# A change to a kernel

A Trainium2 kernel in raw Bass. Each change is traced through the code before it is run; then its result is given, and at the end why.

## The inputs

From the reference program:

~~~python
kernel_name = 'mk_flamingo_gated_d2_seqx_r4_f5c8e8'
~~~

The reference program's inputs, by name, type and shape:

~~~text
x: float32 [4, 512, 256]
ctx_1024: float32 [4, 512, 256]
mask_BxS2_bk1: bool [4, 512]
mask_SxS2_fk1: float32 [512, 512]
g_xattn: float32 [2]
g_ffn: float32 [2]
L0_xattn_relative_bias: float32 [1, 16, 512, 512]
L0_xattn_Wq: float32 [256, 256]
L0_xattn_bq: float32 [256]
L0_xattn_Wk: float32 [256, 256]
L0_xattn_bk: float32 [256]
L0_xattn_Wv: float32 [256, 256]
L0_xattn_bv: float32 [256]
L0_xattn_Wo: float32 [256, 256]
L0_xattn_bo: float32 [256]
L0_ffn_Wp1: float32 [256, 128]
L0_ffn_bp1: float32 [128]
L0_ffn_Wp2: float32 [128, 8]
L0_ffn_bp2: float32 [8]
L0_ffn_W1: float32 [8, 256, 512]
L0_ffn_b1: float32 [8, 512]
L0_ffn_W2: float32 [8, 512, 256]
L0_ffn_b2: float32 [8, 256]
L0_ffn_Wo: float32 [256, 256]
L0_ffn_bo: float32 [256]
L1_xattn_Wq: float32 [256, 256]
L1_xattn_bq: float32 [256]
L1_xattn_Wk: float32 [256, 256]
L1_xattn_bk: float32 [256]
L1_xattn_Wv: float32 [256, 256]
L1_xattn_bv: float32 [256]
L1_xattn_Wo: float32 [256, 256]
L1_xattn_bo: float32 [256]
L1_ffn_gate_w: float32 [8, 256]
L1_ffn_experts_gate_up: float32 [8, 704, 256]
L1_ffn_experts_down: float32 [8, 256, 352]
L1_ffn_shared_gate_w: float32 [704, 256]
L1_ffn_shared_up_w: float32 [704, 256]
L1_ffn_shared_down_w: float32 [256, 704]
L1_ffn_shared_expert_gate_w: float32 [1, 256]
~~~

## The kernel

This version passes the check below. Parts that the changes do not touch are left out, as marked.

~~~python
from contextlib import ExitStack
import concourse.bass as bass
from concourse import mybir
ALU = mybir.AluOpType
ACT = mybir.ActivationFunctionType
F32 = mybir.dt.float32
BF16 = mybir.dt.bfloat16
U32 = mybir.dt.uint32
U8 = mybir.dt.uint8
I32 = mybir.dt.int32
P = 128
HP = P // 2
B, S, D = 4, 512, 256
H, DH = 16, 16
N = B * S
DC = D // P
TT = N // P
QT = S // P
E0, F0, NAV = 8, 512, 128
E1, I1, SI = 8, 352, 704
GW = P // B
HG = 4
VW = 32
SCALE = 1.0 / DH ** 0.5
# ... lines 25 to 33 stand in the diff
SLOT_TILES = -(-(2 * TT + E1 - 1) // 4) * 4
USED_TILES = 2 * TT + E1 - 1
LAST_STEP = USED_TILES - (SLOT_TILES - 4)
TAIL = SI - 5 * P
UP_COLS = 5 * P + 2 * TAIL
SHARED_COLS = [[(0, 0, 0, I1), (I1, 1, 0, 3 * P - I1), (UP_COLS, 0, I1, I1), (UP_COLS + I1, 1, I1, 3 * P - I1)],
# ... lines 40 to 46 left out
def load_context(eng, w, a, layer, ld):
    L = f"L{layer}_xattn_"
    eng.dma_start(w.qk[:, 1, :, :], a[L + "Wk"].rearrange("(c p) n -> p c n", p=P)).then_inc(ld.k, 16)
    eng.dma_start(w.bqk[:, 1, :], a[L + "bk"]).then_inc(ld.k, 16)
    for b in range(B):
        eng.dma_start(w.cT[:, :, b * S:(b + 1) * S],
                      a["ctxT"].rearrange("(c p) n -> p c n", p=P)[:, :, b * S:(b + 1) * S]).then_inc(ld.ctx[b], 16)
def load_rest(eng, sb, w, at, a, layer, ld):
    L = f"L{layer}_xattn_"
    if layer == 0:
        eng.dma_start(w.m8[:, :], a["keymask"]).then_inc(ld.mask, 16)
        eng.dma_start(sb.rawg[:, 0:2], a["g_xattn"].partition_broadcast(P)).then_inc(ld.gates, 16)
        eng.dma_start(sb.rawg[:, 2:4], a["g_ffn"].partition_broadcast(P)).then_inc(ld.gates, 16)
    eng.dma_start(w.bqk[:, 0, :], a[L + "bq"]).then_inc(ld.q, 16)
    eng.dma_start(w.bv[:, :], a[L + "bv"].partition_broadcast(P)).then_inc(ld.v, 16)
    if layer == 0:
        for b in range(B):
            eng.dma_start(sb.x[:, QT * b:QT * (b + 1), :], a["x"][b].rearrange("(t p) d -> p t d", p=P)
                          ).then_inc(ld.x[b], 16)
    eng.dma_start(w.v[:, :, :], a[L + "Wv"].rearrange("(c p) n -> p c n", p=P)).then_inc(ld.v, 16)
    eng.dma_start(w.qk[:, 0, :, :], a[L + "Wq"].rearrange("(c p) n -> p c n", p=P)).then_inc(ld.q, 16)
    eng.dma_start(w.bo[:, :], a[L + "bo"].partition_broadcast(P)).then_inc(ld.o, 16)
    eng.dma_start(w.o[:, :, :], a[L + "Wo"].rearrange("(c p) n -> p c n", p=P)).then_inc(ld.o, 16)
    if layer == 0:
        for j in range(2):
            load_bias(eng, at, a["bias"], 0, j)
    else:
        eng.dma_start(at.bias[:, 0, :, :], a["mask"].rearrange("(t p) k -> p t k", p=P)).then_inc(ld.mask, 16)
def load_bias(eng, at, bias_dram, hg, j):
    src = bias_dram.rearrange("(g j) (t p) k -> g j p t k", j=HG, p=P)
# ... lines 77 to 92 stand in the diff
    consts, gates_ready, q_scaled = sem(tag + "consts"), sem(tag + "gates_ready"), sem(tag + "q_scaled")
    stats_done, mv_done, var_ready = sem(tag + "stats_done"), sem(tag + "mv_done"), sem(tag + "var_ready")
    std_ready, rstd_ready = sem(tag + "std_ready"), sem(tag + "rstd_ready")
    norm_done, turned, xT_kept = sem(tag + "norm_done"), sem(tag + "turned"), sem(tag + "xT_kept")
    proj_done, head_done = sem(tag + "proj_done"), sem(tag + "head_done")
    rest_done, mid_done, low_done = sem(tag + "rest_done"), sem(tag + "mid_done"), sem(tag + "low_done")
    stored = [sem(tag + f"stored{i}") for i in range(PARTS)]
    NK = DC * B
    at.stored, at.loaded_ahead = stored, 1
    at.next_stored = [(stored[DC], 48), (stored[(NK + 1) % PARTS], 48 * ((NK + 1) // PARTS + 1))]
# ... lines 103 to 105 left out
    def place(n):
# ... lines 107 to 109 left out
    def part_rows(n, part):
        which, mo, b = place(n)
        return dram.qk[which, mo * H // 2:(mo + 1) * H // 2, part if which else 2 - part, :, b * S:(b + 1) * S]
    with nc.Block() as block:
        @block.sync
        def _(sp):
            if layer == 0:
                load_rest(sp, sb, w, at, a, layer, ld)
                sp.wait_ge(mask_kept, 1)
                sp.dma_start(dram.keymask, w.mf[:, :]).then_inc(mask_stored, 16)
            for n in range(NT):
                if n == NK + B:
                    sp.wait_ge(stored[0], 48 * (NK // PARTS + 1))
                    if layer == 0:
                        sp.wait_ge(mask_stored, 16)
                        sp.wait_ge(consts, 3)
                    load_qk(sp, at, dram, layer == 0, 0, 0)
                sp.wait_ge(mid_done, n + 1)
                sp.dma_start(part_rows(n, 1), sb.parts[:, n % PARTS, 1, :]).then_inc(stored[n % PARTS], 16)
                sp.wait_ge(low_done, n + 1)
                sp.dma_start(part_rows(n, 2), sb.parts[:, n % PARTS, 2, :]).then_inc(stored[n % PARTS], 16)
            sp.wait_ge(ld.o, 32)
        @block.gpsimd
        def _(pool):
            if layer == 0:
                nc.gpsimd.memset(sb.ident[:, :], 0.0).then_inc(consts, 1)
                pool.wait_ge(consts, 1)
# ... lines 137 to 143 stand in the diff
            nc.gpsimd.memset(at.vq[:, :, :, :, :], 0.0).then_inc(consts, 1)
            pool.wait_ge(consts, 4)
            nc.gpsimd.memset(at.vq[:, :, :, :, DH:DH + 1], 1.0).then_inc(consts, 1)
            pool.wait_ge(consts, 5)
            for n in range(NT):
                pool.wait_ge(mid_done, n + 1)
                if n >= PARTS:
                    pool.wait_ge(stored[n % PARTS], 48 * (n // PARTS))
                nc.gpsimd.tensor_tensor(sb.parts[:, n % PARTS, 2, :], sb.rest[:, n % 4, :], sb.parts[:, n % PARTS, 1, :],
                                        ALU.subtract).then_inc(low_done, 1)
        @block.tensor
        def _(pe):
# ... lines 156 to 167 left out
            def turn(g):
# ... lines 169 to 179 left out
                last.then_inc(turned, 1)
            def project(n):
                which, mo, b = place(n)
                if which == 0:
# ... lines 184 to 188 left out
                src = w.cT if which else sb.xT
                for c in range(DC):
                    last = nc.tensor.matmul(sb.ps[:, n % 4, :], w.qk[:, which, c, mo * P:(mo + 1) * P],
                                            src[:, c, b * S:(b + 1) * S], start=(c == 0), stop=(c == DC - 1))
# ... lines 193 to 198 left out
            pe.wait_ge(consts, 2)
# ... lines 200 to 211 left out
        def _(act):
            if layer == 0:
# ... lines 214 to 216 left out
                act.wait_ge(consts, 2)
            nc.scalar.activation(sb.warm[:, 0:1], sb.ident[:, 0:1], ACT.Sqrt)
            def head(n):
                which, mo, b = place(n)
                act.wait_ge(proj_done, n + 1)
                if n >= PARTS:
                    act.wait_ge(stored[n % PARTS], 48 * (n // PARTS))
                nc.scalar.activation(sb.parts[:, n % PARTS, 0, :], sb.ps[:, n % 4, :], ACT.Identity,
                                     bias=w.bqk[:, which, mo:mo + 1]).then_inc(head_done, 1)
                act.wait_ge(head_done, n + 1)
                act.dma_start(part_rows(n, 0), sb.parts[:, n % PARTS, 0, :]).then_inc(stored[n % PARTS], 16)
            def keep_x(g):
                act.wait_ge(turned, g + 1)
# ... lines 230 to 244 left out
            for n in range(NK + 2, NT):
                head(n)
                if layer == 0 and n == NT - 1:
                    load_bias(act, at, a["bias"], 0, 2)
            nc.scalar.activation(sb.warm[:, 1:2], sb.ident[:, 0:1], ACT.Exp)
        @block.vector
        def _(dve):
            def cut_parts(n):
                which, mo, b = place(n)
# ... lines 254 to 256 left out
                nc.vector.scalar_tensor_tensor(sb.rest[:, n % 4, :], sb.ps[:, n % 4, :], w.bqk[:, which, mo:mo + 1],
                                               sb.parts[:, n % PARTS, 0, :], ALU.add, ALU.subtract).then_inc(rest_done, 1)
                dve.wait_ge(rest_done, n + 1)
                if n >= PARTS:
                    dve.wait_ge(stored[n % PARTS], 48 * (n // PARTS))
                nc.vector.tensor_copy(sb.parts[:, n % PARTS, 1, :], sb.rest[:, n % 4, :]).then_inc(mid_done, 1)
            def keep_v(v):
                dve.wait_ge(v_done, v + 1)
                nc.vector.tensor_tensor(
                    sb.v[:, 2 * v:2 * v + 2, :], sb.ps[:, 4 + v % 4, :].rearrange("p (a d) -> p a d", a=2),
                    w.bv[:, :].unsqueeze(1).to_broadcast([P, 2, D]), ALU.add).then_inc(v_copied, 1)
# ... lines 268 to 272 left out
            def normalise(b):
                for t in range(QT * b, QT * b + QT):
                    nc.vector.tensor_scalar(sb.tok[:, t, 0:D], sb.x[:, t, :], sb.mv[:, t, 0:1], sb.rstd[:, t:t + 1],
                                            ALU.subtract, ALU.mult).then_inc(norm_done, 1)
# ... lines 277 to 287 left out
            nc.vector.tensor_scalar(sb.rstd[:, :], sb.mv[:, :, 1], EPS, None, ALU.add).then_inc(var_ready, 1)
            if layer == 0:
                dve.wait_ge(ld.mask, 16)
                nc.vector.tensor_scalar(w.mf[:, :], w.m8[:, :].bitcast(U8), 1.0, -NEG, ALU.subtract, ALU.mult).then_inc(mask_kept, 1)
# ... lines 292 to 295 left out
            nc.vector.tensor_scalar(w.qk[:, 0, :, :], w.qk[:, 0, :, :], SCALE, None, ALU.mult).then_inc(q_scaled, 1)
# ... lines 297 to 313 left out
            if layer == 1:
                dve.wait_ge(ld.mask, 16)
                nc.vector.tensor_scalar(at.bias[:, 0, :, :], at.bias[:, 0, :, :], MASK_C, None, ALU.mult)
            dve.wait_ge(ld.o, 32)
            nc.vector.tensor_scalar(w.bo[:, :], w.bo[:, :], sb.gates[:, layer:layer + 1], None, ALU.mult)
            for v in range(NV // 2, NV):
# ... lines 320 to 327 stand in the diff
    less_max = sem(tag + "less_max")
    pool_less_max = sem(tag + "pool_less_max")
    turned = sem(tag + "turned")
    exp0, exp1 = sem(tag + "exp0"), sem(tag + "exp1")
    v_ready = sem(tag + "v_ready")
    av_done = sem(tag + "av_done")
    out_kept = sem(tag + "out_kept")
# ... lines 335 to 341 stand in the diff
        for hg in range(GROUPS):
# ... lines 343 to 363 stand in the diff
        @block.sync
        def _(sp):
            def zero_slots(hg):
                sp.wait_ge(at.zeros_ready, 2)
                rows = slice(hg * SLOT_TILES // GROUPS, (hg + 1) * SLOT_TILES // GROUPS)
                dst = dram.xs.rearrange("(r p) d -> p r d", p=P)[:, rows, :]
                sp.dma_start(dst[:, :, 0:D], sb.zeros[:, :].unsqueeze(1).to_broadcast([P, SLOT_TILES // GROUPS, D])
                             ).then_inc(zeroed, 16)
                sp.dma_start(dst[:, :, D:DW], sb.spare[:, rows, :].bitcast(F32)).then_inc(zeroed, 16)
            def body(hg, first, last):
                for parts_stored, count in at.next_stored if first else ():
                    sp.wait_ge(parts_stored, count)
                for b in range(at.loaded_ahead if first else 1, B):
                    sp.wait_ge(scores_done, (hg * 4 + b) * 16 + 16)
                    load_qk(sp, at, dram, per_head_bias, hg, b)
                    for i in range(PARTS) if first and b == 1 else ():
                        sp.wait_ge(at.stored[i], STORED)
                    if zeroed is not None and b == 2:
                        zero_slots(hg)
                if not last:
# ... lines 384 to 408 stand in the diff
                    for qt in range(QT):
                        for r in range(2):
                            rows, col = slice(r * HP, (r + 1) * HP), (kt % 2 * QT + qt) * HP
                            last = nc.tensor.transpose(sb.ps[:, 2 + kt // 2 * 2 + r, col:col + HP],
                                                       at.s[m % 4][rows, qt, kt * P:(kt + 1) * P],
                                                       sb.ident[rows, rows])
                    if kt % 2 == 1:
                        last.then_inc(turned, 1)
            def values(hg, b, kt):
                pe.wait_ge(exp1 if kt >= 2 else exp0, hg * M + HG * b + HG + 1)
# ... lines 419 to 421 left out
                for j in range(HG):
# ... lines 423 to 428 left out
            def turn_out(hg, b):
                pe.wait_ge(out_kept, hg * B + b + 2)
                place = out_place[hg * B + b]
                pe.wait_ge(*ring[place - 3])
                for qt in range(QT):
# ... lines 434 to 454 stand in the diff
                        values(hg, B - 1, kt)
                    turn_out(hg, B - 1)
            groups(pe, body)
        @block.vector
# ... lines 459 to 477 stand in the diff
                dve.wait_ge(out_turned, hg * B + b + 2)
                dve.wait_ge(out_done, hg * B + b + 1)
                nc.vector.reciprocal(at.rsum[:, :, :], turned_out(hg, b)[:, :, :, DH]).then_inc(sums_ready, 1)
            def normalise(hg, b):
                dve.wait_ge(sums_ready, hg * B + b + 1)
                dst = sb.tok[:, b * QT:(b + 1) * QT, 0:D].rearrange("p t (g f) -> p g t f", g=GROUPS)
                nc.vector.tensor_tensor(
# ... lines 485 to 503 stand in the diff
                    invert_sums(hg, B - 1)
                    normalise(hg, B - 1)
            groups(dve, body)
        @block.scalar
        def _(act):
# ... lines 509 to 519 stand in the diff
                nc.scalar.activation(at.pT[:, slot(m // HG, m % HG), 2 * half:2 * half + 2, :],
                                     sb.ps[:, 2 + 2 * half:4 + 2 * half, :], ACT.Exp).then_inc(done, 1)
            def keep_out(hg, b):
                act.wait_ge(av_done, hg * B + b + 1 + 2)
                act.wait_ge(out_turned, hg * B + b + 1)
# ... lines 525 to 531 stand in the diff
                for m in range(M):
                    b, j = m // HG, m % HG
# ... lines 534 to 544 stand in the diff
        @block.gpsimd
        def _(pool):
# ... lines 547 to 572 stand in the diff
    bias_added, proj_done, added = sem(tag + "bias_added"), sem(tag + "proj_done"), sem(tag + "added")
    stats_done, mv_done, var_ready = sem(tag + "stats_done"), sem(tag + "mv_done"), sem(tag + "var_ready")
    std_ready, rstd_ready = sem(tag + "std_ready"), sem(tag + "rstd_ready")
    norm_done, turned, xT_kept = sem(tag + "norm_done"), sem(tag + "turned"), sem(tag + "xT_kept")
    router_loaded = sem(tag + "router_loaded")
    gw_padded, gated, gate_kept = sem(tag + "gw_padded"), sem(tag + "gated"), sem(tag + "gate_kept")
# ... lines 579 to 582 left out
    with nc.Block() as block:
        @block.sync
        def _(sp):
# ... lines 586 to 588 left out
        def _(pe):
# ... lines 590 to 599 left out
            def turn_normed(g):
# ... lines 601 to 605 left out
                turn(g, 2 * (g % 2)).then_inc(turned, 1)
# ... lines 607 to 653 left out
        def _(pool):
            nc.gpsimd.memset(m.gw[:, :, E1 + 1:GW], 0.0).then_inc(gw_padded, 1)
            for g in range(QT):
                xs = tile_of(sb.x, g)
                nc.gpsimd.tensor_tensor(xs, xs, w.bo[:, :].unsqueeze(1).to_broadcast([P, B, D]),
                                        ALU.add).then_inc(bias_added, 1)
        @block.scalar
        def _(act):
# ... lines 662 to 670 left out
            def keep_normed(g):
                act.wait_ge(turned, g + 1)
# ... lines 673 to 688 left out
        def _(dve):
            def add(g):
                dve.wait_ge(bias_added, g + 1)
                for v in range(2):
                    dve.wait_ge(proj_done, 2 * g + v + 1)
                    xs = tile_of(sb.x, g)[:, 2 * v:2 * v + 2, :]
                    nc.vector.scalar_tensor_tensor(xs, sb.ps[:, 4 + 2 * (g % 2) + v, :].rearrange("p (a d) -> p a d", a=2), w.gate, xs,
                                                   ALU.mult, ALU.add).then_inc(added, 1)
            def statistics(g):
# ... lines 698 to 705 left out
                nc.vector.tensor_scalar(sb.rstd[:, B * g:B * (g + 1)], sb.mv[:, B * g:B * (g + 1), 1], EPS, None,
                                        ALU.add).then_inc(var_ready, 1)
            def normalise(g):
# ... lines 709 to 712 left out
                for b in range(B):
                    k = B * g + b
                    nc.vector.tensor_scalar(tile_of(sb.tok, g)[:, b, 0:D], tile_of(sb.x, g)[:, b, :], sb.mv[:, k, 0:1],
                                            sb.rstd[:, k:k + 1], ALU.subtract, ALU.mult).then_inc(norm_done, 1)
# ... lines 717 to 722 left out
def middle_phase(nc, sem, sb, w, at, a, dram, f, ld, stored, cleared, tag):
    turned, kept = sem(tag + "turned"), sem(tag + "kept")
# ... lines 725 to 734 left out
    hid_scaled, hid_added, consts = sem(tag + "hid_scaled"), sem(tag + "hid_added"), sem(tag + "consts")
# ... lines 736 to 743 left out
        after = [key[2 * b], key[2 * b + 1]] + (query[b - 1] if b else []) + (query[b] if b == B - 1 else [])
# ... lines 745 to 758 left out
    def part_rows(use, part):
        which, b, mo = use
        slot = part if which == "k" else 2 - part
        return dram.qk[1 if which == "k" else 0, mo * H // 2:(mo + 1) * H // 2, slot, :, b * S:(b + 1) * S]
    def bias_of(use):
        which = 1 if use[0] == "k" else 0
        return w.bqk[:, which, use[2]:use[2] + 1]
    with nc.Block() as block:
        @block.sync
        def _(sp):
# ... lines 769 to 773 left out
            L = "L1_xattn_"
            sp.dma_start(w.v[:, :, :], a[L + "Wv"].rearrange("(c p) n -> p c n", p=P)).then_inc(ld.v, 16)
            sp.dma_start(w.bv[:, :], a[L + "bv"].partition_broadcast(P)).then_inc(ld.v, 16)
            for b in range(B):
                sp.dma_start(w.cT[:, :, b * S:(b + 1) * S],
                             a["ctxT"].rearrange("(c p) n -> p c n", p=P)[:, :, b * S:(b + 1) * S]).then_inc(ld.ctx[b], 16)
            sp.dma_start(f.wo[:, :, :], a["L0_ffn_Wo"].rearrange("(c p) n -> p c n", p=P)).then_inc(rest_loaded, 16)
            for which, name, loaded in ((1, "k", ld.k), (0, "q", ld.q)):
                sp.dma_start(w.qk[:, which, :, :], a[L + "W" + name].rearrange("(c p) n -> p c n", p=P)).then_inc(loaded, 16)
                sp.dma_start(w.bqk[:, which, :], a[L + "b" + name]).then_inc(loaded, 16)
# ... lines 784 to 789 left out
            def store(m):
                slot = sb.parts[:, m % PARTS, :, :]
                sp.wait_ge(mid_done, m + 1)
                sp.dma_start(part_rows(cuts[m], 1), slot[:, 1, :]).then_inc(stored[m % PARTS], 16)
                sp.wait_ge(low_done, m + 1)
                sp.dma_start(part_rows(cuts[m], 2), slot[:, 2, :]).then_inc(stored[m % PARTS], 16)
# ... lines 796 to 803 left out
            sp.dma_start(at.bias[:, 0, :, :], a["mask"].rearrange("(t p) k -> p t k", p=P)).then_inc(ld.mask, 16)
# ... lines 805 to 808 left out
            for m in range(2, len(cuts)):
                for b in range(2):
                    if m == cuts.index(query[b][0]) + 4:
                        for use in (key[2 * b], query[b][0]):
                            k = cuts.index(use)
                            sp.wait_ge(stored[k % PARTS], 48 * (k // PARTS + 1))
# ... lines 815 to 818 left out
        def _(pool):
# ... lines 820 to 849 left out
        def _(pe):
# ... lines 851 to 908 left out
            def project(use):
                take_u(use)
                which, b, mo = use
# ... lines 912 to 917 left out
                src = w.cT if which == "k" else sb.xT
# ... lines 919 to 994 left out
        def _(act):
# ... lines 996 to 999 left out
            def root(k):
                rows = slice(QT * (k % B), QT * (k % B + 1))
# ... lines 1002 to 1006 left out
            def gelu(b, mo):
# ... lines 1008 to 1010 left out
                nc.scalar.activation(f.h[:, b % 2, mo, :], sb.ps[:, u_bank(ups[b][mo]), :], ACT.Gelu,
                                     bias=f.b1[:, b % 2, mo:mo + 1]).then_inc(gelu_done, 1)
            def head(use):
# ... lines 1014 to 1017 left out
                nc.scalar.activation(sb.parts[:, m % PARTS, 0, :], sb.ps[:, u_bank(use), :], ACT.Identity,
                                     bias=bias_of(use)).then_inc(head_done, 1)
# ... lines 1020 to 1058 left out
        def _(dve):
# ... lines 1060 to 1175 left out
    for dst, src in ((f.w1, args["L0_ffn_W1"]), (f.w2, args["L0_ffn_W2"])):
        sp.dma_start(dst[:, b % 2, :, :], src[bass.ds(e, 1), :, :].rearrange("e (c p) f -> (e p) c f", p=P)
                     ).then_inc(routed[b % 2], 16)
    for dst, src in ((f.b1, args["L0_ffn_b1"]), (f.b2, args["L0_ffn_b2"])):
        sp.dma_start(dst[:, b % 2, :], src[bass.ds(e, 1), :, :].rearrange("e p c -> (e p) c")
                     ).then_inc(routed[b % 2], 16)
def mixture_phase(nc, sem, sb, m, args, scr, zeroed, out):
# ... lines 1183 to 1208 left out
    out_done = sem("out_done")
# ... lines 1210 to 1221 left out
    def tiles(eng, body):
# ... lines 1223 to 1228 left out
    with nc.Block() as block:
        @block.sync
        def _(sp):
# ... lines 1232 to 1262 left out
        def _(pool):
# ... lines 1264 to 1322 left out
            for b in range(B):
                pool.wait_ge(y_loaded[b], 16 * 2)
                rows = slice(QT * b, QT * (b + 1))
# ... lines 1326 to 1328 left out
        def _(pe):
# ... lines 1330 to 1437 left out
        def _(act):
# ... lines 1439 to 1443 left out
            def shared_silu(blocks):
                for half, b in blocks:
                    for i in range(SC):
# ... lines 1447 to 1450 left out
                        src = slice(0, TAIL) if joint(half, i) else slice(0, P)
# ... lines 1452 to 1480 left out
        def _(dve):
# ... lines 1482 to 1490 left out
            def gating():
# ... lines 1492 to 1516 left out
                nc.vector.tensor_tensor(m.hot[:, 2, :, :], m.hot[:, 0, :, :], m.hot[:, 1, :, :], ALU.add).then_inc(hot_ready, 1)
# ... lines 1518 to 1552 left out
            def shared_prod(half, b, ready=0):
                for i in range(SC):
                    k, g, rows = shared_tile(half, b, i), half * B + b, shared_rows(half, i)
# ... lines 1556 to 1559 left out
                    nc.vector.tensor_tensor(hidden(half, b, i)[rows], m.g[rows, k % 2, :],
                                            sb.ps[rows, bank, :], ALU.mult).then_inc(s_prod, 1)
                    if i < ready:
                        expert_add(i)
            def shared_add(half, b):
                for q in range(QT):
                    t = b * QT + q
                    dve.wait_ge(s_down, half * TT + t + 1)
                    nc.vector.scalar_tensor_tensor(sb.x[:, t, :], sb.ps[:, down_bank(half, b, q), 0:D], m.w[:, 2, t:t + 1],
                                                   sb.x[:, t, :], ALU.mult, ALU.add).then_inc(x_added, 1)
            def expert_add(b):
                dve.wait_ge(x_added, b * QT + QT)
                dve.wait_ge(y_summed, b + 1)
                rows = slice(QT * b, QT * (b + 1))
                nc.vector.tensor_tensor(sb.x[:, rows, :], sb.x[:, rows, :], m.yg[1][:, rows, :],
                                        ALU.add).then_inc(y_added, 1)
# ... lines 1576 to 1594 left out
            def body(it, first, last):
                for u in range(step_tiles(last)):
# ... lines 1597 to 1599 left out
                    elif not first:
# ... lines 1601 to 1603 left out
            tiles(dve, body)
# ... lines 1605 to 1616 left out
def build(nc, a, out):
    ctx = ExitStack()
    with ctx:
        names = [0]
        layer_sems, used = [ctx.enter_context(ExitStack())], []
        def sem(name):
            used.append(layer_sems[0].enter_context(nc.semaphore(name)))
            return used[-1]
        def buffers(stack):
            def made(name, shape, dt):
                names[0] += 1
                return stack.enter_context(nc.sbuf_tensor(f"{name}_{names[0]}", shape, dt))
            return made
        def dram(name, shape, dt):
            return nc.dram_tensor(name, shape, dt, kind="Internal").ap()
        sb, buf = Names(), buffers(ctx)
        sb.x = buf("x", [P, TT, D], F32)
        sb.tok = buf("tok", [P, TT, DW], F32)
        sb.xT = buf("xT", [P, DC, N], F32)
        sb.ident = buf("ident", [P, P], F32)
        sb.stats = buf("stats", [P, TT, 6], F32)
        sb.mv = buf("mv", [P, TT, 2], F32)
        sb.std = buf("std", [P, TT], F32)
        sb.rstd = buf("rstd", [P, TT], F32)
        sb.gates = buf("gates", [P, 4], F32)
        sb.rawg = buf("rawg", [P, 4], F32)
        sb.gate03 = buf("gate03", [P, 1], F32)
        sb.warm = buf("warm", [P, 2], F32)
        sb.zeros = buf("zeros", [P, D], F32)
        sb.spare = buf("spare", [P, SLOT_TILES, DW - D], I32)
        sb.ps = ctx.enter_context(nc.psum_tensor("ps", [P, 8, 512], F32))
# ... lines 1648 to 1651 left out
        scratch.keymask = dram("keymask_scratch", [B, S], BF16)
        scratch.xs = dram("slots_in", [SLOT_TILES * P, DW], F32)
        scratch.ys = dram("slots_out", [2 * N + SLOT_TILES * P, D], F32)
        scratch.qk = [dram(f"qk_scratch{i}", [2, H, 3, DH, N], BF16) for i in range(2)]
        def input_loads(layer):
            ld, made = Names(), lambda name: ctx.enter_context(nc.semaphore(f"L{layer}_{name}_loaded"))
            ld.k, ld.v, ld.q, ld.o, ld.mask, ld.gates = [made(s) for s in ("k", "v", "q", "o", "mask", "gates")]
            ld.x, ld.ctx = [made(f"x{b}") for b in range(B)], [made(f"ctx{b}") for b in range(B)]
            return ld
# ... lines 1661 to 1668 stand in the diff
            aw.v = made("v", [P, DC, D], F32)
            aw.bqk = made("bqk", [P, 2, DC], F32)
            aw.bv = made("bv", [P, D], F32)
            aw.cT = made("cT", [P, DC, N], F32)
            sb.rest = made("rest", [P, 4, S], F32)
            sb.parts = made("parts", [P, PARTS, 3, S], BF16)
            aw.m8 = made("m8", [B, S // 4], U32)
            aw.mf = made("mf", [B, S], BF16)
        mem, pm, at = ExitStack(), ExitStack(), Names()
# ... lines 1678 to 1680 left out
        for layer in range(2):
            if layer == 0:
                at.qk_loaded = [sem(f"qk_loaded{i}") for i in range(2)]
            at.bias_loaded = [sem(f"bias_loaded{j}") for j in range(HG)]
            dr = Names()
            dr.qk, dr.keymask, dr.xs = scratch.qk[layer], scratch.keymask, scratch.xs
# ... lines 1687 to 1689 left out
            with ExitStack() as am:
                buf = buffers(am)
                s01 = buf("s", [P, 2, QT, S], F32)
                at.s = [s01[:, i, :, :] for i in range(2)] + [
                    sb.xT[:, i, :].rearrange("p (t k) -> p t k", t=QT) for i in range(2)]
                at.pT = buf("pT", [P, 2 * HG - 1, QT, S], F32)
                at.oT = buf("oT", [P, S], F32)
                at.nmax = buf("nmax", [P, 4, QT], F32)
                at.rsum = buf("rsum", [P, QT, HG], F32)
                zeroed = sem("zeroed") if layer == 1 else None
                attention_phase(nc, sem, sb, at, dr, a["bias"] if layer == 0 else None, zeroed, f"a{layer}_")
# ... lines 1701 to 1707 left out
            with ExitStack() as fm:
                if layer == 0:
# ... lines 1710 to 1724 left out
                    f.h = buf("h", [P, 2, F0 // P, S], F32)
                    f.rT = buf("rT", [P, DC, S], F32)
# ... lines 1727 to 1729 left out
                    next_dr.qk = scratch.qk[1]
                    stored = [ctx.enter_context(nc.semaphore(f"L1_stored{i}")) for i in range(PARTS)]
                    at.qk_loaded = [ctx.enter_context(nc.semaphore(f"L1_qk_loaded{i}")) for i in range(2)]
# ... lines 1733 to 1735 left out
                    middle_phase(nc, sem, sb, aw, at, a, next_dr, f, ld, stored, cleared, "m_")
                    first_layer.close()
                    at.stored, at.loaded_ahead, at.next_stored = stored, 2, []
# ... lines 1739 to 1760 left out
                    m.tiles = buf("tiles", [P, E1], F32)
# ... lines 1762 to 1790 left out
    for half in range(2):
# ... lines 1792 to 1794 left out
    for place, h, src, n in SHARED_COLS[half]:
# ... lines 1796 to 1798 left out
    for chunk, row, h, src, n in SHARED_ROWS[half]:
# ... lines 1800 to 1843 left out
~~~

## The check

Each version is built for the chip and then run in the instruction-level simulator with its race detector on. The run must end, and the outputs must be finite and agree with the reference within bounds. A version can fail by a data race, a semaphore race, a deadlock, NaN or inf, wrong values, a read of memory that it has not written, or a refusal by the build. The simulator fills memory that was never written with NaN and refuses most reads of bytes that still belong to an earlier tile.

## Change 1, to the kernel above

~~~diff
--- before.py
+++ after.py
@@ -25,9 +25,11 @@
 DW = D + 4
 EPS = 1e-5
 NEG = -1.0e30
+ACT_FIRST, ACT_PLAIN, ACT_EXTRA, EXTRA_HEAD = (0, 1), (0,), (0, 2), 2
 MASK_C = -1000000000.0
-RUNS = [(0, 3), (3, 2), (5, 1)]
-KS = DH * 6
+PASSES = 2
+RUNS = [(0, 0, 3), (1, 0, 2), (1, 2 * DH, 1)]
+KS = 2 * DH
 PARTS = 8
 STORED = 48 * (4 * B // PARTS)
 EARLY = 2
@@ -77,16 +79,19 @@
     eng.dma_start(at.bias[:, j, :, :], src[bass.ds(hg, 1), j, :, :, :].rearrange("g p t k -> (g p) t k")
                   ).then_inc(at.bias_loaded[j], 16)
 def load_qk(eng, at, dram, per_head_bias, hg, b):
-    for start, count in RUNS:
-        rows = slice(start * DH, (start + count) * DH)
-        for which, dst, first in ((0, at.qs, 3 - count), (1, at.ks, 0)):
-            src = dram.qk[which, :, first:first + count, :, b * S:(b + 1) * S].rearrange(
-                "(g j) s d t -> g (s d) j t", j=HG)
-            eng.dma_start(dst[rows, b % 2, :, :], src[bass.ds(hg, 1)].rearrange("g p j t -> (g p) j t")
-                          ).then_inc(at.qk_loaded[b % 2], 16)
-    if per_head_bias:
-        eng.dma_start(at.ks[KS:KS + 1, b % 2, :, :],
-                      dram.keymask[b:b + 1, :].unsqueeze(1).to_broadcast([1, HG, S])
+    for pas, row, count in RUNS:
+        row += 1 if per_head_bias and row == KS else 0
+        for half in range(2):
+            rows = slice(half * HP + row, half * HP + row + count * DH)
+            for which, dst, first in ((0, at.qs, 3 - count), (1, at.ks, 0)):
+                src = dram.qk[which, :, first:first + count, :, b * S:(b + 1) * S].rearrange(
+                    "(g j h) s d t -> g h (s d) j t", j=HG // 2, h=2)
+                eng.dma_start(dst[rows, b % 2, pas, :, :],
+                              src[bass.ds(hg, 1), half].rearrange("g p j t -> (g p) j t")
+                              ).then_inc(at.qk_loaded[b % 2], 16)
+    for half in range(2 if per_head_bias else 0):
+        eng.dma_start(at.ks[half * HP + KS:half * HP + KS + 1, b % 2, PASSES - 1, :, :],
+                      dram.keymask[b:b + 1, :].unsqueeze(1).to_broadcast([1, HG // 2, S])
                       ).then_inc(at.qk_loaded[b % 2], 16)
 def projection_phase(nc, sem, sb, w, at, a, dram, layer, ld, tag):
     mask_kept, mask_stored = sem(tag + "mask_kept"), sem(tag + "mask_stored")
@@ -137,7 +142,10 @@
                 nc.gpsimd.affine_select(out=sb.ident[:, :], in_=sb.ident[:, :], compare_op=ALU.not_equal, fill=1.0,
                                         base=0, pattern=[[-1, P]], channel_multiplier=1).then_inc(consts, 1)
                 pool.wait_ge(consts, 2)
-                nc.gpsimd.memset(at.qs[KS:KS + 1, :, :, :], 1.0).then_inc(consts, 1)
+                for half in range(2):
+                    ones = at.qs[half * HP + KS:half * HP + KS + 1, :, PASSES - 1, :, :]
+                    fill = nc.gpsimd.memset(ones, 1.0)
+                fill.then_inc(consts, 1)
                 pool.wait_ge(consts, 3)
             else:
                 pool.nop().then_inc(consts, 3)
@@ -320,8 +328,8 @@
                 keep_v(v)
 def attention_phase(nc, sem, sb, at, dram, bias_dram, zeroed, tag):
     per_head_bias = bias_dram is not None
-    K = KS + 1 if per_head_bias else KS
-    LOADS = 2 * len(RUNS) + (1 if per_head_bias else 0)
+    KEPT = [3 * DH, 3 * DH + 1 if per_head_bias else 3 * DH]
+    LOADS = 4 * len(RUNS) + (2 if per_head_bias else 0)
     qk_loaded, bias_loaded = at.qk_loaded, at.bias_loaded
     scores_done = sem(tag + "scores_done")
     biased = sem(tag + "biased")
@@ -335,7 +343,6 @@
     out_turned = sem(tag + "out_turned")
     sums_ready = sem(tag + "sums_ready")
     out_done = sem(tag + "out_done")
-    granted = sem(tag + "granted")
     GROUPS = H // HG
     M = HG * B
     def groups(eng, body):
@@ -343,21 +350,42 @@
             body(hg, hg == 0, hg == GROUPS - 1)
     def before(hg, b):
         return (hg, b - 1) if b else (hg - 1, B - 1)
-    ring = []
-    for u in range(GROUPS * M * QT):
-        ring.append((biased, u + 1 + 2))
-        g, at_tile = divmod(u - 9, 16)
-        if at_tile == 0 and g >= 2:
-            ring.append((out_done, g - 2 + 1 + 1))
-    ring += [(out_done, GROUPS * B - 1 + 1), (out_done, GROUPS * B + 1)]
-    tile_place = [i for i, (read, _) in enumerate(ring) if read is biased]
-    out_place = [i for i, (read, _) in enumerate(ring) if read is out_done]
+    HEADS = GROUPS * M
+    AHEAD = 10
+    order = [(n, k) for n in range(2) for k in range(QT)]
+    order += [(n + i, k) for n in range(2, HEADS, 2) for k in range(QT) for i in range(2)]
+    at_order = {tile: u for u, tile in enumerate(order)}
     def act_tiles(n):
-        return 2 if n < 2 else 1
-    def less_by_act(n):
-        return sum(act_tiles(i) for i in range(n + 1))
+        return ACT_FIRST if n < 2 else ACT_EXTRA if n % HG == EXTRA_HEAD else ACT_PLAIN
+    def pool_tiles(n):
+        tiles = order[4 * n:4 * n + 8]
+        return [(i, k) for i, k in tiles if k not in act_tiles(i)]
+    act_upto, pool_upto = {}, {}
+    for n in range(HEADS):
+        act_upto[n] = sum(len(act_tiles(i)) for i in range(n + 1))
+    pool_order = [tile for n in range(0, HEADS, 2) for tile in pool_tiles(n)]
+    for place, (n, k) in enumerate(pool_order):
+        pool_upto[n] = place + 1
+    ring, tile_place, out_place = [], [], []
+    def ring_tiles(count):
+        for u in range(len(tile_place), min(len(tile_place) + count, len(order))):
+            tile_place.append(len(ring))
+            ring.append((biased, u + 1 + 2))
+    def ring_out():
+        out_place.append(len(ring))
+        ring.append((out_done, len(out_place) + 1))
+    ring_tiles(AHEAD)
+    for n in range(HEADS):
+        ring_tiles(2)
+        if n % HG == 0 and n >= 2 * HG:
+            ring_out()
+        ring_tiles(2)
+    ring_out()
+    ring_out()
     def ring_bank(place):
         return (0, 1, 7)[place % 3]
+    def tiles_issued(n):
+        return AHEAD + 4 * n
     def slot(b, j):
         return j + HG * (b % 2) if j < HG - 1 else j
     with nc.Block() as block:
@@ -384,25 +412,32 @@
                     sp.wait_ge(scores_done, (hg * 4 + 4) * 16 + 16)
                     load_qk(sp, at, dram, per_head_bias, hg + 1, 0)
                     for j in range(HG if per_head_bias else 0):
-                        sp.wait_ge(biased, hg * 64 + 4 * (M - HG + j) + 4 + 2)
+                        sp.wait_ge(biased, at_order[hg * M + M - HG + j, QT - 1] + 1 + 2)
                         load_bias(sp, at, bias_dram, hg + 1, j)
             groups(sp, body)
         @block.tensor
         def _(pe):
             pe.nop().then_inc(scores_done, 32)
-            def scores(hg, m, qts):
-                b, j = m % M // HG, m % HG
-                for qt in qts:
-                    if j == 0 and qt == 0:
-                        pe.wait_ge(qk_loaded[b % 2], (hg * 2 + (m // HG) // 2 + 1) * (16 * LOADS))
-                    place = tile_place[hg * 64 + 4 * m + qt]
-                    if place >= 3:
-                        pe.wait_ge(*ring[place - 3])
-                    nc.tensor.matmul(sb.ps[:, ring_bank(place), :], at.qs[0:K, b % 2, j, qt * P:(qt + 1) * P],
-                                     at.ks[0:K, b % 2, j, :], start=True, stop=True).then_inc(scores_done, 1)
+            def scores(u):
+                for pas in range(PASSES):
+                    for n, k in order[u:u + 2]:
+                        hg, b, j = n // M, n % M // HG, n % HG
+                        place = tile_place[at_order[n, k]]
+                        if pas == 0:
+                            if j == 0 and k == 0:
+                                pe.wait_ge(qk_loaded[b % 2], (hg * 2 + b // 2 + 1) * (16 * LOADS))
+                            if place >= 3:
+                                pe.wait_ge(*ring[place - 3])
+                        rows = slice(j % 2 * HP, j % 2 * HP + KEPT[pas])
+                        last = nc.tensor.matmul(sb.ps[:, ring_bank(place), :],
+                                                at.qs[rows, b % 2, pas, j // 2, k * P:(k + 1) * P],
+                                                at.ks[rows, b % 2, pas, j // 2, :],
+                                                start=(pas == 0), stop=(pas == PASSES - 1))
+                        if pas == PASSES - 1:
+                            last.then_inc(scores_done, 1)
             def turn(hg, m):
-                pe.wait_ge(less_max, less_by_act(hg * M + m))
-                pe.wait_ge(pool_less_max, QT * (hg * M + m + 1) - less_by_act(hg * M + m))
+                pe.wait_ge(less_max, act_upto[hg * M + m])
+                pe.wait_ge(pool_less_max, pool_upto[hg * M + m])
                 for kt in range(QT):
                     if kt % 2 == 0:
                         pe.wait_ge(exp1 if kt else exp0, hg * M + m + 1)
@@ -434,21 +469,21 @@
                     last = nc.tensor.transpose(sb.ps[:, ring_bank(place), qt * P:(qt + 1) * P], at.oT[:, qt * P:(qt + 1) * P],
                                                sb.ident[:, :])
                 last.then_inc(out_turned, 1)
-            scores(0, 0, range(QT))
-            scores(0, 1, range(QT))
+            for u in range(0, AHEAD, 2):
+                scores(u)
             def body(hg, first, last):
                 for m in range(M):
                     b, j = m // HG, m % HG
-                    ahead = not (last and m + 2 >= M)
+                    u = tiles_issued(hg * M + m)
                     if not (first and b == 0):
                         values(*before(hg, b), j)
-                    if ahead:
-                        scores(hg, m + 2, (0, 1))
+                    if u < len(order):
+                        scores(u)
                     if j == 0 and not (first and b < 2):
                         turn_out(*before(*before(hg, b)))
                     turn(hg, m)
-                    if ahead:
-                        scores(hg, m + 2, (2, 3))
+                    if u + 2 < len(order):
+                        scores(u + 2)
                 if last:
                     turn_out(hg, B - 2)
                     for kt in range(QT):
@@ -459,19 +494,17 @@
         def _(dve):
             dve.nop().then_inc(biased, 2)
             dve.nop().then_inc(out_done, 1)
-            def add_bias(hg, m, qts):
-                b, j = m % M // HG, m % HG
-                for qt in qts:
-                    u = 4 * m + qt + 1
-                    if per_head_bias and b == 0 and qt == 0:
-                        dve.wait_ge(bias_loaded[j], (hg + (m // M + 1)) * 16)
-                    dve.wait_ge(scores_done, hg * 64 + (u + 32))
-                    if qt == 0:
-                        dve.wait_ge(turned, (hg * M + m) * 2 + 2)
-                    dve.sem_inc(granted, 1)
-                    nc.vector.tensor_tensor_reduce(
-                        at.s[m % 4][:, qt, :], sb.ps[:, ring_bank(tile_place[u - 1 + hg * 64]), :], at.bias[:, j if per_head_bias else 0, qt, :],
-                        -1.0, 3.0e38, ALU.add, ALU.min, at.nmax[:, m % 4, qt:qt + 1]).then_inc(biased, 1)
+            def add_bias(u):
+                n, k = order[u]
+                hg, b, j = n // M, n % M // HG, n % HG
+                if per_head_bias and b == 0 and k == 0:
+                    dve.wait_ge(bias_loaded[j], (hg + 1) * 16)
+                dve.wait_ge(scores_done, u + 1 + 32)
+                if k == 0:
+                    dve.wait_ge(turned, n * 2 + 2)
+                nc.vector.tensor_tensor_reduce(
+                    at.s[n % 4][:, k, :], sb.ps[:, ring_bank(tile_place[u]), :], at.bias[:, j if per_head_bias else 0, k, :],
+                    -1.0, 3.0e38, ALU.add, ALU.min, at.nmax[:, n % 4, k:k + 1]).then_inc(biased, 1)
             def turned_out(hg, b):
                 return sb.ps[:, ring_bank(out_place[hg * B + b]), :].rearrange("p (t j w) -> p t j w", t=QT, j=HG)
             def invert_sums(hg, b):
@@ -485,19 +518,19 @@
                     dst[:, bass.ds(hg, 1), :, :].rearrange("p g t (j d) -> p (g t) j d", j=HG),
                     turned_out(hg, b)[:, :, :, 0:DH], at.rsum[:, :, :].unsqueeze(3).to_broadcast([P, QT, HG, DH]),
                     ALU.mult).then_inc(out_done, 1)
-            add_bias(0, 0, range(QT))
-            add_bias(0, 1, range(QT))
+            for u in range(AHEAD):
+                add_bias(u)
             def body(hg, first, last):
                 for m in range(M):
                     b, j = m // HG, m % HG
-                    ahead = not (last and m + 2 >= M)
-                    if ahead:
-                        add_bias(hg, m + 2, (0, 1))
+                    u = tiles_issued(hg * M + m)
+                    for i in range(2) if u < len(order) else ():
+                        add_bias(u + i)
                     if j == 0 and not (first and b < 2):
                         invert_sums(*before(*before(hg, b)))
                         normalise(*before(*before(hg, b)))
-                    if ahead:
-                        add_bias(hg, m + 2, (2, 3))
+                    for i in range(2, 4) if u + 2 < len(order) else ():
+                        add_bias(u + i)
                 if last:
                     invert_sums(hg, B - 2)
                     normalise(hg, B - 2)
@@ -509,11 +542,11 @@
             act.nop().then_inc(exp0, 1)
             act.nop().then_inc(exp1, 1)
             act.nop().then_inc(out_kept, 1)
-            def subtract_max(hg, m, qts):
-                for qt in qts:
-                    act.wait_ge(biased, hg * 64 + 4 * m + qt + 1 + 2)
-                    s = at.s[m % 4][:, qt, :]
-                    nc.scalar.activation(s, s, ACT.Identity, bias=at.nmax[:, m % 4, qt:qt + 1],
+            def subtract_max(n):
+                for k in act_tiles(n):
+                    act.wait_ge(biased, at_order[n, k] + 1 + 2)
+                    s = at.s[n % 4][:, k, :]
+                    nc.scalar.activation(s, s, ACT.Identity, bias=at.nmax[:, n % 4, k:k + 1],
                                          scale=-1.0).then_inc(less_max, 1)
             def exps(hg, m, half, done):
                 act.wait_ge(turned, (hg * M + m) * 2 + half + 1 + 8)
@@ -525,7 +558,7 @@
                 nc.scalar.activation(at.oT[:, :], sb.ps[:, 6, :], ACT.Copy).then_inc(out_kept, 1)
             if per_head_bias:
                 load_bias(act, at, bias_dram, 0, 3)
-            subtract_max(0, 0, range(act_tiles(0)))
+            subtract_max(0)
             for i in range(PARTS):
                 act.wait_ge(at.stored[i], STORED)
             def body(hg, first, last):
@@ -534,11 +567,11 @@
                     if j == 3 and not (first and b == 0):
                         keep_out(*before(hg, b))
                     if first and m == 0:
-                        subtract_max(0, 1, range(act_tiles(1)))
+                        subtract_max(1)
                     exps(hg, m, 0, exp0)
                     exps(hg, m, 1, exp1)
                     if not (last and m + 2 >= M):
-                        subtract_max(hg, m + 2, (0,))
+                        subtract_max(hg * M + m + 2)
                 if last:
                     keep_out(hg, B - 1)
             groups(act, body)
@@ -547,26 +580,27 @@
             pool.nop().then_inc(turned, 8)
             pool.nop().then_inc(av_done, 2)
             pool.nop().then_inc(out_turned, 1)
-            def subtract_max(hg, m, qts):
-                for qt in qts:
-                    pool.wait_ge(biased, hg * 64 + 4 * m + qt + 1 + 2)
-                    s = at.s[m % 4][:, qt, :]
-                    nc.gpsimd.tensor_tensor(s, at.nmax[:, m % 4, qt:qt + 1].to_broadcast([P, S]), s,
-                                            ALU.subtract).then_inc(pool_less_max, 1)
+            def subtract_max(n, k):
+                pool.wait_ge(biased, at_order[n, k] + 1 + 2)
+                s = at.s[n % 4][:, k, :]
+                nc.gpsimd.tensor_tensor(s, at.nmax[:, n % 4, k:k + 1].to_broadcast([P, S]), s,
+                                        ALU.subtract).then_inc(pool_less_max, 1)
             def keep_values(hg, b):
                 pool.wait_ge(av_done, hg * B + b + 1)
                 src = sb.v[:, b * QT:(b + 1) * QT, :].rearrange("p t (g f) -> p g t f", g=GROUPS)
                 nc.gpsimd.tensor_copy(
                     at.vq[:, b % 2, :, :, 0:DH],
                     src[:, bass.ds(hg, 1), :, :].rearrange("p g t (j d) -> p (g t) j d", j=HG)).then_inc(v_ready, 1)
-            for m in range(2):
-                subtract_max(0, m, range(act_tiles(m), QT))
+            for n, k in pool_tiles(0):
+                subtract_max(n, k)
             def body(hg, first, last):
                 for m in range(M):
                     if m % HG == 1:
                         keep_values(hg, m // HG)
-                    if not (last and m + 2 >= M):
-                        subtract_max(hg, m + 2, (1, 2, 3))
+                    n = (hg * M + m) // 2 * 2 + 2
+                    for i, (head, k) in enumerate(pool_tiles(n) if n < HEADS else ()):
+                        if (i < 3) == (m % 2 == 0):
+                            subtract_max(head, k)
             groups(pool, body)
 def output_phase(nc, sem, sb, w, tag, args, m):
     tok_turned, tok_kept = sem(tag + "tok_turned"), sem(tag + "tok_kept")
@@ -1661,8 +1695,8 @@
         def attention_buffers(layer, at, made):
             sb.v = made("v", [P, TT, D], F32)
             at.bias = made("bias", [P, HG if layer == 0 else 1, QT, S], F32)
-            at.qs = made("qs", [P, 2, HG, S], BF16)
-            at.ks = made("ks", [P, 2, HG, S], BF16)
+            at.qs = made("qs", [P, 2, PASSES, HG // 2, S], BF16)
+            at.ks = made("ks", [P, 2, PASSES, HG // 2, S], BF16)
             at.vq = made("vq", [P, 2, QT, HG, VW], F32)
         def projection_buffers(made):
             aw.qk = made("qk", [P, 2, DC, D], F32)
~~~

### Trace

1. Hunks in the diff's order.
   - Constants: `ACT_FIRST` and its companions, `PASSES = 2`, new `RUNS`, `KS` 96 to 32.
   - `load_qk`: q/k slices go to two 64-partition halves and two passes of `at.qs`/`at.ks`, on `qk_loaded`.
   - Projection pool: two memsets of ones rows, one `consts` increment.
   - `KEPT`, `LOADS`; `granted` removed.
   - Tables `order`, `at_order`, `act_upto`, `pool_upto`, `ring`, over banks 0, 1, 7.
   - SP: bias reload wait. PE: `scores(u)` in pairs and passes, and `turn` waits. DVE: `add_bias(u)`. ACT and pool: `subtract_max`. Buffers: shapes of `qs`, `ks`.

2. Do the rows cover the same products? Pass 0 has rows 0..47 (count 3). Pass 1 has rows 0..31 (count 2), then 16 rows at 32, or at 33 in layer 0. q starts at part `3 - count`, k at 0, so the product sets are the old six. `KEPT` is 48 and 49 (48 in layer 1). In layer 0 row 32 of pass 1 holds ones in q and keymask in k. For half 1 the rows are 64..111, then 64..95, 96, 97..112. Every row read is written.

3. Do heads match? `"(g j h) s d t -> g h (s d) j t"` with j=2, h=2 gives head 4g+2j+h. PE reads half `j % 2`, index `j // 2`. Head 3 is half 1, index 1 on both sides. Strides of s (DH*N) and d (N) merge, and the DMA's partition step is dim 0 alone.

4. Load counts: 3 runs × 2 halves × 2 tensors = 12, plus 2 masks = 14. `LOADS` is 4*3+2 = 14, or 12 without the mask. The mask destination is [1, 2, S] and the source is the same. Buffer bytes: 2*2*2*512*2 = 8192 per partition, as 2*4*512*2 was. The middle phase's call of `load_qk` is in omitted lines; its printed helper yields 12 increments of 16 per batch for layer 1.

5. Is one increment enough for two memsets? They touch partitions 32 and 96, on different Q7 cores. The Trainium skill's GPSIMD page says that a core starts instruction N+1 after its share of N, and that an instruction completes when all eight cores have signalled. The second memset's completion therefore covers the first. `consts` still goes 1, 2, 3. The DMA loads never touch row 32 or 96 of q's pass 1 in layer 0, so the ones survive reloads.

6. `order`: tiles 0..7 are heads 0 and 1; from 8 on, even head n has index 4n+2k and head n+1 has 4n+2k+1. Its length is 8+31*8 = 256. Batch blocks stay contiguous in sixteens because pairs never cross a block. SP's wait `(hg*4 + b) * 16 + 16`, less the initial 32, asks for all blocks up to two before, which are those holding the same `b % 2` slot. It closes.

7. Ring against PE order. The preamble issues tiles 0..9. Head n then issues 10+4n and the next, `turn_out` where n%4==0 and n>=8, `turn`, then 12+4n and the next. The ring loop appends 2, an out, 2 under the same condition, and two outs at the end: 14+2 = 16 outs. Head 61 issues 254 and 255; `u + 2` is 256 and is skipped, and heads 62 and 63 issue none. The first out's value is 2, and `out_done` starts at 1, so the first `normalise` meets it.

8. Can a pair wait on itself? Pairs are adjacent places, so the second tile's `place - 3` is at latest tile u-2, finished in an earlier pair. Tile 3 waits for `biased` 3, which is 2 initial plus tile 0. After an out at place p, tiles at p+1 and p+2 wait on tiles before it, and the tile at p+3 waits on `out_done`. DVE normalises before adding bias to the tiles at p+1 and p+2, so this is met.

9. PSUM in `scores`: the sequence is pass 0 of A, pass 0 of B, pass 1 of A, pass 1 of B. Do two row tiles meet in one bank? A and B are adjacent places, hence different banks of (0, 1, 7), and each bank's two matmuls use the same half. The `first_mm` of B clears only B's bank, by the skill's PSUM page. The next user of a bank waits for DVE's read, which itself waits for pass 1 through `scores_done >= u + 1 + 32`. Both operands start at partition 0 or 64 with at most 49 rows, a legal row position. Increments come in tile order since matmuls complete in program order.

10. Reuse of `at.s[n % 4]` and `nmax`: tile (n, 0) waits for `turned` 2n+2, with 8 initial. Head 4 needs 10, head 0 turned; head 5 needs 12. Tiles 16 and 17 are issued by PE in head 1 after `turn(1)`, so DVE's wait at 17 is reachable. Tiles 24 and 25 come after `turn(3)`. Later k follow k=0 on DVE. `turn` waits for all subtractions of its head, so `nmax` readers have finished too. Early tiles 8 and 9 use `sb.xT` space, whose earlier users are in another block.

11. ACT counts: `act_upto` is 2, 4, 6, 7, 8. Head 2 takes k=0 and 2. Could ACT block on tile (2,2), index 12? PE issues it after `turn(0)`, and ACT reaches it after `exps(0)`, so no cycle. For head 14, tile 60 is issued in head 12 after `turn_out` and `turn(12)`; its ring wait is on a tile DVE handled before `invert_sums`. The needed `keep_out` ran in head 11. Closed.

12. Pool: pair 0 gives (0,2),(0,3),(1,2),(1,3), `pool_upto` 2 and 4. Pair 2 gives (2,1),(3,1),(3,2),(2,3),(3,3), `pool_upto` 8 and 9. Body head 0 does the first three, up to tile 13, which DVE reaches in head 0. Head 1 does the other two, up to tile 15. `turn(2)` needs 8 and gets it. Pair 4 has six tiles, three and three. At head 62, n is 64 and nothing runs. Each tile is subtracted exactly once by ACT or pool. `keep_values(1)` at head 5 needs `av_done` 2, which the initial nop gives; later ones need values that PE finished a block earlier.

13. Bias: tiles (16hg + j, 0) each wait for their own `bias_loaded[j]` at (hg+1)*16. SP reloads j after `at_order[hg*M + 12 + j, 3] + 3`: tiles 54, 55, 62, 63 for hg 0, each the last reader of that j. Tile 9 needs bias 3, which ACT loads before its first `biased` wait. Tile 64's q/k load is issued before those waits. No cycle.

14. `granted` has its increment removed with its declaration, and no printed wait names it. The `tensor_tensor` on pool reads only SBUF.

15. Weighing: no fault was found in rows, counts, banks or order. The riskiest new access is the interleaved accumulation from partition halves 0 and 64. It is closed by `ring_bank(place)` on adjacent places and by `pe.wait_ge(*ring[place - 3])`. The forecast is that the check is passed; what remains is the unprinted call in the middle phase.

Verdict before the run: it passes the check (chance of passing: 88 in 100).

### Result

The version failed with a data race.

~~~text
RaceCondition: Single-core race (core 0)
READ(qk_scratch1) without proper synchronization with prior op WRITE(qk_scratch1) that updates L1_stored4 to 64, but this READ only waited on L1_stored4 >= 48. Both are SDMA packets (numbered per (queue, engine) ring, over the whole run, in the order their producers registered them): prior is packets on HWDGE queue of Activation (qActDynamicHW) engines 0,1,2,3,4,5,6,7 (#36 on engine 0); current is packets on HWDGE queue of SP (qSPDynamicHW) engines 0,1,2,3,4,5,6,7,8,9,10,11,12,13,14,15 (#375 on engine 0): different DMA queues, and nothing but a waited semaphore orders packets across queues. Re [cut]
Prior Instruction I-6996 : ACT DMACopy wait:S[m_head_done]>=13 out=[dt.bfloat16@qk_scratch1_set+66560:[[98304, 8], [2048, 16], [1, 512]]] in=[dt.bfloat16@parts_47_set+6144:[[12288, 128], [1, 1], [1, 512]]] queue=qActDynamicHW mode=Copy oob_is_err=True cce_op=AluOpType.bypass single_packet=False ant_dge_precooked=False  update:S[L1_stored4]+=16
Current Instruction I-7429 :  SP DMACopy wait:S[a1_scores_done]>=48 out=[dt.bfloat16@qs_38_set:[[4096, 48], [512, 2], [1, 512]]] in=[dt.bfloat16@qk_scratch1_set+1024:[[2048, 48], [196608, 2], [1, 512]]] queue=qSPDynamicHW mode=Copy oob_is_err=True cce_op=AluOpType.bypass single_packet=False ant_dge_precooked=True  update:S[L1_qk_loaded0]+=16
~~~

## Trying a fix

The prior write is use 12 of the middle phase: `m_head_done` 13 and `L1_stored4` 64 give part 0 at column 1024, batch 2. The read is layer 1's `load_qk` for hg 0, b 2, behind `a1_scores_done` 48. The message is cut after "queues. Re". With `at.loaded_ahead` 2, SP's loop starts at b 2, so its STORED waits, tied to `b == 1`, never run. Before the change tile 15 followed `turn(0, 1)`, which needed an exponential that ACT runs after its own STORED waits. `AHEAD = 10` puts `scores(14)` before that turn, and `turn(0, 0)` needs only the initial `exp0` and `exp1`. SP needs all eight counts of 96 before its first b 2 load. Waiting there serves both layers and keeps the new tile order; later loads follow on SP.

~~~diff
--- before.py
+++ after.py
@@ -404,7 +404,7 @@
                 for b in range(at.loaded_ahead if first else 1, B):
                     sp.wait_ge(scores_done, (hg * 4 + b) * 16 + 16)
+                    for i in range(PARTS) if first and b == 2 else ():
+                        sp.wait_ge(at.stored[i], STORED)
                     load_qk(sp, at, dram, per_head_bias, hg, b)
-                    for i in range(PARTS) if first and b == 1 else ():
-                        sp.wait_ge(at.stored[i], STORED)
                     if zeroed is not None and b == 2:
                         zero_slots(hg)
~~~

SP now waits directly for 96 on each stored semaphore before it reads batch 2 or 3, in both layers. Sixteen uses over eight semaphores, three stores of 16 each, make exactly 96, and ACT already waits for the same counts, so no deadlock should arise. Layer 0 keeps its waits between the b 1 and b 2 loads. The remaining risk is another dependence, in left-out lines, that the delayed tile 15 used to cover, or a fault the race hid in layer 1. Chance of passing: 88 in 100.

The patched version passed the check.

The patched version passed, so neither a deadlock nor a second fault appeared; it was not run on a chip. The patch cures the fault and keeps the new tile order. "SP needs all eight counts of 96 before its first b 2 load" asks too much: by `part_rows` the stores of batch 3 go to other columns than this load reads, and only the batch 3 loads after it need them. The old order also had all eight waits before that load, by way of ACT. The first cause's "needs only the initial `exp0` and `exp1`" is false: `turn(0, 0)` also has `pe.wait_ge(less_max, act_upto[hg * M + m])` and the `pool_less_max` wait. The cause stands, since ACT runs `subtract_max(0)` before its STORED waits and the pool has no such waits. The sixteen uses rest on left-out lines.

## Why change 1 failed

A read of DRAM needs a wait for the writes of the same bytes, and `scores_done` gave that only by way of PE and ACT: the old `turn(0, 1)` asked for `exp0` 2. The new order cut this path in layer 1. A chip is exposed too: by the Trainium skill's DMA page, a shared engine or queue does not order such DMAs, so the completion semaphore must. Whether stale data would appear is not run.

The trace in hindsight. Step 6 went wrong by omission. It took `sp.wait_ge(scores_done, (hg * 4 + b) * 16 + 16)` as protection for the reused `b % 2` slot, which is right, and closed there without asking who had written the source `dram.qk`. Step 4 treated layer 1's early loads only as a count, and step 15 called the remaining risk an unprinted call.

The printed assignment of 2 to `at.loaded_ahead`, beside `if first and b == 1`, was enough to raise the question for layer 1. Tracing back from tile 15 in both orders would then have answered it.

Step 5 was wrong that the two memsets run "on different Q7 cores". The cores of a Pool compute instruction are counted from the start partition of its operand, so each one-partition memset is the first core's share. Its conclusion that one increment is enough holds.

Step 7 listed the new issue order correctly, but used it only for the ring and never asked which orderings the earlier issue had removed.

To carry over. When a change issues work earlier on one engine, list each load released by that work's semaphore and recheck that the writes of its DRAM source are still waited for, in each layer's own loop range, since the old order may have carried that wait through another engine.
